# A change to a kernel

A Trainium2 kernel in raw Bass. Each change is traced through the code before it is run; then its result is given, and at the end why.

## The inputs

From the reference program:

~~~python
kernel_name = 'mk_adaln_d2_jaxref_r8_f3b2fb'
~~~

The reference program's inputs, by name, type and shape:

~~~text
L0_attn_x: float32 [2, 1024, 128]
L0_attn_WQ: float32 [128, 128]
L0_attn_WK: float32 [128, 128]
L0_attn_WV: float32 [128, 128]
L0_attn_WO: float32 [128, 128]
L0_ffn_gate_w: float32 [64, 128]
L0_ffn_gate_bias: float32 [64]
L0_ffn_eg_w: float32 [64, 64, 128]
L0_ffn_eu_w: float32 [64, 64, 128]
L0_ffn_ed_w: float32 [64, 128, 64]
L0_ffn_sg_w: float32 [128, 128]
L0_ffn_su_w: float32 [128, 128]
L0_ffn_sd_w: float32 [128, 128]
L0_c: float32 [2, 128]
L0_wmod: float32 [128, 768]
L1_attn_ln0_w: float32 [128]
L1_attn_ln0_b: float32 [128]
L1_attn_ln1_w: float32 [4, 128]
L1_attn_ln1_b: float32 [4, 128]
L1_attn_ln2_w: float32 [4, 128]
L1_attn_ln2_b: float32 [4, 128]
L1_attn_time_decay: float32 [4, 128]
L1_attn_time_first: float32 [4, 128]
L1_attn_tmk: float32 [4, 128]
L1_attn_tmv: float32 [4, 128]
L1_attn_tmr: float32 [4, 128]
L1_attn_Wk: float32 [4, 128, 128]
L1_attn_Wv: float32 [4, 128, 128]
L1_attn_Wr: float32 [4, 128, 128]
L1_attn_Wo: float32 [4, 128, 128]
L1_attn_cmk: float32 [4, 128]
L1_attn_cmr: float32 [4, 128]
L1_attn_Wck: float32 [4, 512, 128]
L1_attn_Wcv: float32 [4, 128, 512]
L1_attn_Wcr: float32 [4, 128, 128]
L1_ffn_gate_w: float32 [128, 8]
L1_ffn_w1: float32 [8, 128, 64]
L1_ffn_w2: float32 [8, 64, 128]
L1_ffn_w3: float32 [8, 128, 64]
L1_c: float32 [2, 128]
L1_wmod: float32 [128, 768]
~~~

## The kernel

This version passes the check below. Parts that the changes do not touch are left out, as marked.

~~~python
import math
from contextlib import ExitStack
import concourse.bass as bass
from concourse import mybir
ALU = mybir.AluOpType
ACT = mybir.ActivationFunctionType
F32 = mybir.dt.float32
BF16 = mybir.dt.bfloat16
AX_X = mybir.AxisListType.X
P = 128
B = 2
S = 1024
# ... lines 13 to 16 left out
H = 16
DK = P // H
HG = 4
NG = B * H // HG
NEG = -1e30
ROWS = 9 * DK
# ... lines 23 to 30 left out
    def sb(self, name, shape, dt=F32):
        return self.ctx.enter_context(self.nc.sbuf_tensor(name, shape, dt))
    def sem(self, name):
        return self.nc.alloc_semaphore(name)
# ... lines 35 to 47 left out
def ln_centre(pe, G, n, src, par=None):
# ... lines 49 to 52 left out
def ln_variance(pe, G, n, par=None):
    par = n % 2 if par is None else par
    pe.wait_ge(G.ln.squared, n + 1)
    if not isinstance(n, int) or n >= 2:
        pe.wait_ge(G.ln.rstd, n - 1)
    pe.matmul(G.bank[2 + par][:, :], G.mean[:, :], G.sq[:, par, :], start=True, stop=True)\
        .then_inc(G.ln.variance, 1)
def ln_square(act, G, n, par=None):
    par = n % 2 if par is None else par
    act.wait_ge(G.ln.centred, n + 1)
    if not isinstance(n, int) or n >= 2:
        act.wait_ge(G.ln.variance, n - 1)
    act.activation(G.sq[:, par, :], G.bank[par][:, :], ACT.Square).then_inc(G.ln.squared, 1)
def ln_rstd(act, G, n, par=None):
    par = n % 2 if par is None else par
    act.wait_ge(G.ln.variance, n + 1)
    if not isinstance(n, int) or n >= 2:
        act.wait_ge(G.ln.scaled, n - 1)
    act.activation(G.rs[:, par, :], G.bank[2 + par][:, :], ACT.Ln, bias=G.eps[:, 0:1])\
        .then_inc(G.ln.logged, 1)
    act.wait_ge(G.ln.logged, n + 1)
    act.activation(G.rs[:, par, :], G.rs[:, par, :], ACT.Exp, scale=-0.5).then_inc(G.ln.rstd, 1)
def ln_scale(dve, G, n, dst, w, par=None):
    par = n % 2 if par is None else par
    dve.wait_ge(G.ln.rstd, n + 1)
    dve.scalar_tensor_tensor(dst, G.bank[par][:, :], w, G.rs[:, par, :], ALU.mult, ALU.mult)\
        .then_inc(G.ln.scaled, 1)
class Global:
    pass
def stage_setup(nc, G, A):
    mem = G.mem
    with ExitStack() as ctx:
        m = Memory(nc, ctx)
        x_tok = m.sb("x_tok", [P, NT, P])
        w_nat = m.sb("w_nat", [P, 4, P])
        wo_sp = m.sb("wo_sp", [P, H, 32])
        gate_nat = m.sb("gate_nat", [64, P])
        vec_rows = m.sb("vec_rows", [46, P])
        c_t = m.sb("c_t", [P, 2, B])
        c_silu = m.sb("c_silu", [P, 2, B])
        wmod = m.sb("wmod", [P, 2, 6, P])
        sign = m.sb("sign", [P, 2, 2, B])
        mag = m.sb("mag", [P, 2, 2, B])
        x_in = [mem.sem(f"x_in{c}") for c in range(NC)]
        w_in, vec_in, c_in = mem.sem("w_in"), mem.sem("vec_in"), mem.sem("c_in")
        const_zero, const_done = mem.sem("const_zero"), mem.sem("const_done")
        centre_done, sp_zero, sp_done = mem.sem("centre_done"), mem.sem("sp_zero"), mem.sem("sp_done")
        silu_done = mem.sem("silu_done")
        x_turned, x_kept = mem.sem("x_turned"), mem.sem("x_kept")
        w_turned, w_kept = mem.sem("w_turned"), mem.sem("w_kept")
        mod_psum, mod_step, mod_done = mem.sem("mod_psum"), mem.sem("mod_step"), mem.sem("mod_done")
        x_d = A["L0_attn_x"].rearrange("b (t p) c -> p (b t) c", p=P)
        with nc.Block() as block:
            @block.sync
            def _(sp):
                for c in range(NC):
                    sp.dma_start(x_tok[:, 4 * c:4 * c + 4, :], x_d[:, 4 * c:4 * c + 4, :]).then_inc(x_in[c], 16)
                for i, name in enumerate(["WQ", "WK", "WV", "WO"]):
                    sp.dma_start(w_nat[:, i, :], A["L0_attn_" + name]).then_inc(w_in, 16)
                sp.dma_start(gate_nat[:, :], A["L0_ffn_gate_w"]).then_inc(w_in, 16)
                sp.dma_start(G.gate1[:, :], A["L1_ffn_gate_w"]).then_inc(vec_in, 16)
                sp.dma_start(G.gate_bias[:, :], A["L0_ffn_gate_bias"].rearrange("(o e) -> o e", o=1)
                             .to_broadcast([P, 64])).then_inc(vec_in, 16)
            @block.scalar
            def _(act):
                for i in range(2):
                    with nc.allow_non_contiguous_dma(reason="two columns of 128"):
                        act.dma_start(c_t[:, i, :], A[f"L{i}_c"].rearrange("b p -> p b")).then_inc(c_in, 16)
                    act.dma_start(wmod[:, i, :, :], A[f"L{i}_wmod"].rearrange("k (j m) -> k j m", j=6))\
                        .then_inc(c_in, 16)
                for v, name in enumerate(VECS):
                    act.dma_start(vec_rows[4 * v:4 * v + 4, :], A["L1_attn_" + name]).then_inc(vec_in, 16)
                for v, name in enumerate(["ln0_w", "ln0_b"]):
                    act.dma_start(vec_rows[44 + v:45 + v, :], A["L1_attn_" + name].rearrange("(o c) -> o c", o=1))\
                        .then_inc(vec_in, 16)
                act.wait_ge(c_in, 64)
                act.activation(c_silu[:, :, :], c_t[:, :, :], ACT.Silu).then_inc(silu_done, 1)
                load_act_set(nc, act, EXP_LN_SET)
                for c in range(1, NC, 2):
                    act.wait_ge(x_turned, c + 1)
                    act.copy(G.x[:, chunk(c)], G.bank[c][:, :]).then_inc(x_kept, 1)
                act.wait_ge(w_turned, 3)
                act.activation(G.decay[:, :], G.bank[6][:, 4 * DECAY:4 * DECAY + 4], ACT.Exp)\
                    .then_inc(w_kept, 1)
            @block.gpsimd
            def _(pool):
                pool.memset(G.ident[:, :], 0.0).then_inc(const_zero, 1)
                pool.memset(G.mask_qk[:, :], 0.0).then_inc(const_zero, 1)
                pool.memset(G.mask_kq[:, :], 0.0).then_inc(const_zero, 1)
                pool.memset(G.den_row[:, :], 0.0).then_inc(const_zero, 1)
                pool.wait_ge(const_zero, 4)
                pool.affine_select(out=G.ident[:, :], in_=G.ident[:, :], compare_op=ALU.not_equal, fill=1.0, base=0,
                                   pattern=[[-1, P]], channel_multiplier=1).then_inc(const_done, 1)
                pool.affine_select(out=G.mask_qk[:, :], in_=G.mask_qk[:, :], compare_op=ALU.is_ge, fill=NEG, base=0,
                                   pattern=[[-1, P]], channel_multiplier=1).then_inc(const_done, 1)
                pool.affine_select(out=G.mask_kq[:, :], in_=G.mask_kq[:, :], compare_op=ALU.is_ge, fill=NEG, base=0,
                                   pattern=[[1, P]], channel_multiplier=-1).then_inc(const_done, 1)
                pool.affine_select(out=G.den_row[:, :].rearrange("p (g r) -> p g r", g=4),
# ... lines 151 to 162 stand in the diff
                dve.wait_ge(w_in, 80)
                dve.wait_ge(sp_zero, 1)
                dve.tensor_copy(wo_sp[:, :, 0:DK], w_nat[:, 3, :].rearrange("p (h d) -> p h d", h=H))\
                    .then_inc(sp_done, 1)
                for c in range(0, NC, 2):
                    dve.wait_ge(x_turned, c + 1)
                    dve.tensor_copy(G.x[:, chunk(c)], G.bank[c][:, :]).then_inc(x_kept, 1)
                dve.wait_ge(w_turned, 1)
                for i in range(2):
                    dve.tensor_copy(G.wqkv[:, i, :].rearrange("p (d h) -> p h d", d=DK),
                                    G.bank[4][:, chunk(i, P)].rearrange("p (h d) -> p h d", h=H))
                dve.tensor_copy(G.wqkv[:, 2, :], G.bank[4][:, chunk(2, P)]).then_inc(w_kept, 1)
                dve.wait_ge(w_turned, 2)
                dve.tensor_copy(G.wo_t[:, :, :], G.bank[5][:, :].rearrange("p (i m) -> p i m", i=4))\
                    .then_inc(w_kept, 1)
                dve.wait_ge(w_turned, 3)
                dve.wait_ge(w_kept, 3)
                dve.tensor_copy(G.vec[:, :], G.bank[6][:, 0:46]).then_inc(w_kept, 1)
                dve.tensor_copy(G.gate0[:, :], G.bank[6][:, 64:128]).then_inc(w_kept, 1)
                dve.tensor_scalar(G.decay[:, :], G.decay[:, :], -1.0, None, ALU.mult).then_inc(w_kept, 1)
                dve.wait_ge(mod_psum, 1)
                dve.tensor_copy(G.mod[:, :, :, :],
                                G.bank[7][:, 0:24].rearrange("p (l j b) -> p l j b", l=2, j=6)).then_inc(mod_step, 1)
                dve.wait_ge(mod_step, 1)
                gates = G.mod[:, :, 2:6:3, :]
                ones = G.mod[:, :, 1:5:3, :]
                dve.tensor_scalar(sign[:, :, :, :], gates, 0.0, 2.0, ALU.is_ge, ALU.mult).then_inc(mod_step, 1)
                for l in range(2):
                    dve.scalar_tensor_tensor(mag[:, l], gates[:, l], -1.0, gates[:, l], ALU.mult, ALU.max)\
                        .then_inc(mod_step, 1)
                dve.tensor_scalar(ones, ones, 1.0, None, ALU.add).then_inc(mod_step, 1)
                dve.wait_ge(mod_step, 5)
                dve.tensor_scalar(mag[:, :, :, :], mag[:, :, :, :], 0.25, None, ALU.max).then_inc(mod_step, 1)
                dve.wait_ge(mod_step, 6)
                for l in range(2):
                    dve.scalar_tensor_tensor(gates[:, l], sign[:, l], -1.0, mag[:, l], ALU.add, ALU.mult)\
                        .then_inc(mod_done, 1)
            @block.tensor
            def _(pe):
                pe.wait_ge(const_done, 4)
                for c in range(NC):
                    pe.wait_ge(x_in[c], 16)
                    for t in range(4):
                        mm = pe.transpose(G.bank[c][:, chunk(t, P)], x_tok[:, 4 * c + t, :], G.ident[:, :])
                    mm.then_inc(x_turned, 1)
                pe.wait_ge(w_in, 80)
                for i in range(3):
                    mm = pe.transpose(G.bank[4][:, chunk(i, P)], w_nat[:, i, :], G.ident[:, :])
                mm.then_inc(w_turned, 1)
                pe.wait_ge(sp_done, 1)
                for g in range(4):
                    mm = pe.transpose(G.bank[5][:, chunk(g, P)],
                                      wo_sp[:, 4 * g:4 * g + 4, :].rearrange("p h r -> p (h r)"), G.ident[:, :])
                mm.then_inc(w_turned, 1)
                pe.wait_ge(vec_in, 16 * (2 + len(VECS) + 2))
                pe.transpose(G.bank[6][:, 0:46], vec_rows[:, :], G.ident[0:46, 0:46])
                pe.transpose(G.bank[6][:, 64:128], gate_nat[:, :], G.ident[0:64, 0:64]).then_inc(w_turned, 1)
                pe.wait_ge(silu_done, 1)
                for l in range(2):
                    for j in range(6):
                        k = (l * 6 + j) * B
                        mm = pe.matmul(G.bank[7][:, k:k + B], wmod[:, l, j, :], c_silu[:, l, :],
                                       start=True, stop=True)
                mm.then_inc(mod_psum, 1)
def stage_qkv(nc, G):
    mem = G.mem
    with ExitStack() as ctx:
        m = Memory(nc, ctx)
        h = m.sb("h_attn", [P, T])
        part = G.part
        rest = m.sb("rest", [P, 2, 2, CH])
        h_step, h_done = mem.sem("h_step"), mem.sem("h_done")
        qk_psum, v_psum, v_kept = mem.sem("qk_psum"), mem.sem("v_psum"), mem.sem("v_kept")
        hi_done, r1_done, mid_done, lo_done = mem.sem("hi_done"), mem.sem("r1_done"), mem.sem("mid_done"), mem.sem("lo_done")
        parts_out = G.parts_out
        v_pad = mem.sem("v_pad")
        sa, ca = G.mod[:, 0, 0, :], G.mod[:, 0, 1, :]
        with nc.Block() as block:
            @block.tensor
            def _(pe):
                def project(c):
                    pe.wait_ge(h_done, c + 1)
                    for i in range(2):
                        if c >= 1:
                            pe.wait_ge(lo_done, 2 * (c - 1) + i + 1)
                        pe.matmul(G.bank[4 + i][:, :], G.wqkv[:, i, :], h[:, chunk(c)], start=True, stop=True)\
                            .then_inc(qk_psum, 1)
                    if c >= 1:
                        pe.wait_ge(v_kept, c)
                    for t in range(4):
                        mm = pe.matmul(G.bank[6][:, chunk(t, P)], h[:, chunk(4 * c + t, P)], G.wqkv[:, 2, :],
                                       start=True, stop=True)
                    mm.then_inc(v_psum, 1)
                ln_centre(pe, G, 0, G.x[:, chunk(0)])
                for c in range(NC):
                    if c + 1 < NC:
                        ln_centre(pe, G, c + 1, G.x[:, chunk(c + 1)])
                    ln_variance(pe, G, c)
                    if c >= 1:
                        project(c - 1)
                project(NC - 1)
            @block.scalar
            def _(act):
                def keep(c):
                    for i in range(2):
                        act.wait_ge(qk_psum, 2 * c + i + 1)
                        if c >= 2:
                            act.wait_ge(parts_out[i][c % 2], (16, 48)[i])
                        act.copy(part[:, i, 0, c % 2, :], G.bank[4 + i][:, :]).then_inc(hi_done, 1)
                    act.wait_ge(v_psum, c + 1)
                    for g in range(4):
                        mm = act.copy(G.va[:, 4 * (c // 2) + g, 4 * (c % 2):4 * (c % 2) + 4, :, 0:DK],
                                      G.bank[6][:, :].rearrange("p (t g h d) -> p g t h d", t=4, g=4, h=4)[:, g])
                    mm.then_inc(v_kept, 1)
                ln_square(act, G, 0)
                for c in range(NC):
                    if c + 1 < NC:
                        ln_square(act, G, c + 1)
                    ln_rstd(act, G, c)
                    if c == 0:
                        act.wait_ge(v_pad, 1)
                    if c >= 1:
                        keep(c - 1)
                keep(NC - 1)
            @block.vector
            def _(dve):
                def split(c):
                    for i in range(2):
                        n = 2 * c + i + 1
                        dve.wait_ge(hi_done, n)
                        dve.tensor_tensor(rest[:, i, c % 2, :], G.bank[4 + i][:, :], part[:, i, 0, c % 2, :],
                                          ALU.subtract).then_inc(r1_done, 1)
                    for i in range(2):
                        n = 2 * c + i + 1
                        dve.wait_ge(r1_done, n)
                        dve.tensor_copy(part[:, i, 1, c % 2, :], rest[:, i, c % 2, :]).then_inc(mid_done, 1)
                    for i in range(2):
                        n = 2 * c + i + 1
                        dve.wait_ge(mid_done, n)
                        dve.tensor_tensor(part[:, i, 2, c % 2, :], rest[:, i, c % 2, :], part[:, i, 1, c % 2, :],
                                          ALU.subtract).then_inc(lo_done, 1)
                for c in range(NC):
                    b = c // 2
                    ln_scale(dve, G, c, h[:, chunk(c)], ca[:, b:b + 1])
                    dve.wait_ge(G.ln.scaled, c + 1)
                    dve.tensor_scalar(h[:, chunk(c)], h[:, chunk(c)], sa[:, b:b + 1], None, ALU.add)\
                        .then_inc(h_done, 1)
                    if c >= 1:
                        split(c - 1)
                split(NC - 1)
            @block.gpsimd
            def _(pool):
                pool.memset(G.va[:, :, :, :, :], 0.0).then_inc(h_step, 1)
                pool.wait_ge(h_step, 1)
                pool.memset(G.va[:, :, :, :, DK:DK + 1], 1.0).then_inc(v_pad, 1)
            @block.sync
            def _(sp):
                def store(c):
                    sp.wait_ge(lo_done, 2 * c + 1)
                    sp.dma_start(G.rows_d[0].rearrange("(a d) h t -> (d h) a t", a=3)[:, :, chunk(c)],
                                 part[:, 0, :, c % 2, :]).then_inc(parts_out[0][c % 2], 16)
                    sp.wait_ge(lo_done, 2 * c + 2)
                    for a in range(3):
                        sp.dma_start(G.rows_d[1].rearrange("(r a d) h t -> a (d h) r t", r=3, a=3)[a][:, :, chunk(c)],
                                     part[:, 1, :, c % 2, :]).then_inc(parts_out[1][c % 2], 16)
                store(0)
                store(1)
                for par in range(2):
                    sp.wait_ge(parts_out[0][par], 16)
                    sp.wait_ge(parts_out[1][par], 48)
                sp.wait_ge(G.ones_done, 1)
                load_group(sp, G, 0)
                store(2)
                store(3)
def load_group(sp, G, g):
    heads, tokens = bass.ds(HG * (g % 4), HG), bass.ds((g // 4) * S, S)
    for r in range(3):
        sp.dma_start(G.qa[3 * DK * r:3 * DK * (r + 1), g % RING, :, :], G.rows_d[0][:, heads, tokens])\
            .then_inc(G.qk_in, 16)
    sp.dma_start(G.ka[0:ROWS, g % RING, :, :], G.rows_d[1][:, heads, tokens]).then_inc(G.qk_in, 16)
def stage_attention(nc, G):
    mem = G.mem
    SCALE = 1.0 / math.sqrt(DK)
    PIECES = [(h, i, k0, min(CH, (i + 1) * P - k0), i if k0 == 0 else 4 + i)
              for h in range(HG) for i in range(8) for k0 in range(0, (i + 1) * P, CH)]
    NP = len(PIECES)
    UNITS = [(c, j, p) for c in range(2) for j in range(4 * c + 4) for p in range(2)]
    NU = len(UNITS)
    NQ = NU // 2
    AHEAD = [6] + [1] * (NU - 1)
    SCHED, at = [], 0
    for u in range(NU):
        k, l = min(NP - at, AHEAD[u]), min(NP - at - min(NP - at, AHEAD[u]), 1)
        SCHED.append((range(at, at + k), range(at + k, at + k + l)))
        at += k + l
    assert at == NP
    PV_C0 = 9
    DEN_C0, OUT_C0 = PV_C0 + 2, PV_C0 + 5
    with ExitStack() as ctx:
        m = Memory(nc, ctx)
        qa, ka, qk_in = G.qa, G.ka, G.qk_in
        va_g = [m.sb(f"va_g{i}", [P, 8, HG, 32]) for i in range(2)]
        pt = m.sb("pt", [P, 4, 2, CH])
        part_max = m.sb("part_max", [P, HG, 12])
        top = m.sb("top", [P, HG, 8])
        neg = m.sb("neg", [P, 3, HG, 8], BF16)
        neg_rest = m.sb("neg_rest", [P, 2, HG, 8])
        neg_t = m.sb("neg_t", [3 * HG * 8, P], BF16)
# ... lines 371 to 383 left out
        def groups(eng, body):
            with eng.Fori(0, NG // 2 - 1) as pair:
                for k in range(2):
                    body(2 * pair + k, k, True)
            body(NG - 2, 0, True)
            body(NG - 1, 1, False)
        with nc.Block() as block:
            @block.sync
            def _(sp):
# ... lines 393 to 404 left out
                with sp.Fori(0, NG - 3) as g:
# ... lines 406 to 411 left out
                with sp.Fori(NG - 3, NG - 1) as g:
                    neg_rows(g + 1)
            @block.gpsimd
            def _(pool):
                for g in range(2):
                    pool.tensor_copy(va_g[g][:, :, :, :], G.va[:, g, :, :, :]).then_inc(v_in, 1)
                with pool.Fori(1, NG // 2) as pair:
                    for k in range(2):
                        g = 2 * pair + k
                        pool.wait_ge(pv_done, NQ * (g - 1))
                        pool.tensor_copy(va_g[k][:, :, :, :],
                                         G.va[:, bass.ds(g, 1), :, :, :].rearrange("p o t h r -> p (o t) h r"))\
                            .then_inc(v_in, 1)
            @block.tensor
            def _(pe):
                def pieces(g, which):
                    for n in which:
                        h, i, k0, nk, _ = PIECES[n]
# ... lines 430 to 435 left out
                        mm = pe.matmul(bank[:, 0:nk], qa[0:ROWS, g % RING, h, chunk(i, P)],
                                       ka[0:ROWS, g % RING, h, k0:k0 + nk], start=True, stop=True)
# ... lines 438 to 441 left out
                def scores(g, u):
# ... lines 443 to 449 left out
                    for k in range(2):
                        out = score_bank[u % 2][:, k, :]
                        diagonal = j >= 4 * c
                        mm = pe.matmul(out[:, 0:n], ka[0:ROWS + 3, g % RING, 2 * p + k, chunk(j, P)],
# ... lines 454 to 458 left out
                def outputs(g, k, q):
                    c, j, _ = UNITS[2 * q]
# ... lines 461 to 467 left out
                    for h in range(HG):
# ... lines 469 to 476 left out
                def turn_neg(g):
                    pe.wait_ge(max_step, 6 * (g + 1))
                    pe.transpose(misc[:, :].bitcast(BF16)[0:3 * HG * 8, 0:P], neg[:, :, :, :].rearrange("p a h t -> p (a h t)"),
# ... lines 480 to 503 left out
            def _(act):
# ... lines 505 to 525 left out
            def _(dve):
# ... lines 527 to 548 left out
                def keep_neg(g):
                    dve.wait_ge(neg_turned, g + 1)
                    dve.wait_ge(neg_in, 48 * g)
                    dve.tensor_copy(neg_t[:, :], misc[:, :].bitcast(BF16)[0:3 * HG * 8, 0:P]).then_inc(neg_kept, 1)
# ... lines 553 to 578 left out
def stage_router(nc, G):
    mem = G.mem
    E, GROUPS, KEEP_GROUPS, TOP = 64, 8, 4, 6
    PER = E // GROUPS
    with ExitStack() as ctx:
# ... lines 584 to 598 left out
        wo_psum, x_new, h_done = mem.sem("wo_psum"), mem.sem("x_new"), mem.sem("h2_done")
# ... lines 600 to 606 left out
        with nc.Block() as block:
            @block.tensor
            def _(pe):
# ... lines 610 to 615 left out
                def logits(c):
                    pe.wait_ge(h_done, c + 1)
# ... lines 618 to 642 left out
            def _(act):
                for c in range(NC):
                    ln_square(act, G, n0 + c)
                    ln_rstd(act, G, n0 + c)
                    act.wait_ge(logit_psum, c + 1)
                    act.activation(score[:, 4 * c:4 * c + 4, :],
                                   G.bank[5][:, 0:4 * E].rearrange("p (t e) -> p t e", t=4), ACT.Exp, scale=-1.0)\
                        .then_inc(exp_done, 1)
            @block.vector
            def _(dve):
# ... lines 653 to 715 left out
                for c in range(NC):
# ... lines 717 to 720 left out
                    dve.tensor_scalar(G.h[:, chunk(c)], G.h[:, chunk(c)], sb_[:, c // 2:c // 2 + 1], None, ALU.add)\
                        .then_inc(h_done, 1)
# ... lines 723 to 727 left out
            def _(sp):
                for c in range(NC):
                    sp.wait_ge(comb_split, 5 * c + 5)
                    sp.dma_start(G.comb_d[:, :, chunk(c)], part[:, c % 2, :, :]).then_inc(comb_out[c % 2], 16)
                for k in range(2):
                    sp.wait_ge(comb_out[k], 16 * NC // 2)
def stage_experts(nc, G, A):
    mem = G.mem
    STEPS = 33
    with ExitStack() as ctx:
# ... lines 738 to 742 left out
        one = m.sb("one", [1, CH], BF16)
# ... lines 744 to 751 left out
        silu_done, gu_done, hid_done = mem.sem("moe_silu_done"), mem.sem("moe_gu_done"), mem.sem("moe_hid_done")
# ... lines 753 to 762 left out
        with nc.Block() as block:
            @block.sync
            def _(sp):
# ... lines 766 to 790 left out
            def _(pool):
                pool.memset(sel6[:, :], 1.0).then_inc(sel_done, 1)
                pool.memset(one[:, :], 1.0).then_inc(sel_done, 1)
                pool.wait_ge(sel_done, 2)
                pool.affine_select(out=sel6[:, 0:64], in_=sel6[:, 0:64], compare_op=ALU.is_ge, fill=0.0, base=2,
                                   pattern=[[0, 64]], channel_multiplier=-1).then_inc(sel_done, 1)
                pool.affine_select(out=sel6[:, 64:P], in_=sel6[:, 64:P], compare_op=ALU.is_ge, fill=0.0, base=-3,
                                   pattern=[[0, 64]], channel_multiplier=1).then_inc(sel_done, 1)
            @block.tensor
            def _(pe):
# ... lines 801 to 810 left out
                def step(s, k, last=False):
                    for c in range(NC):
                        if c == 0:
                            pe.wait_ge(w_kept, s + 1)
                        if before(s, c):
                            pe.wait_ge(silu_done, 4 * s + c)
# ... lines 817 to 847 left out
            def _(act):
                def keep_weights(s, k):
                    act.wait_ge(w_turned, s + 1)
                    if not isinstance(s, int) or s >= 2:
                        act.wait_ge(y_psum, 4 * (s - 1))
                    act.copy(wt[k][:, :, :], t_bank[:, 0:3 * P].rearrange("p (j m) -> p j m", j=3)).then_inc(w_kept, 1)
                def step(s, k, last=False):
                    for c in range(NC):
                        act.wait_ge(g_psum, 4 * s + c + 1)
                        if not isinstance(s, int) or 4 * s + c >= 2:
                            act.wait_ge(gu_done, 4 * s + c - 1)
                        act.activation(sg[:, c % 2, :], g_bank[:, :], ACT.Silu).then_inc(silu_done, 1)
                        if c == 1 and not last:
                            keep_weights(s + 1, 1 - k)
                keep_weights(0, 0)
                steps(act, step)
                load_act_set(nc, act, EXP_LN_SET)
            @block.vector
            def _(dve):
                def step(s, k, last=False):
                    for c in range(NC):
                        n = 4 * s + c
                        dve.wait_ge(silu_done, n + 1)
                        dve.wait_ge(u_psum, n + 1)
                        dve.tensor_tensor(gu[:, c % 2, :], sg[:, c % 2, :], u_bank[:, :], ALU.mult).then_inc(gu_done, 1)
                        dve.wait_ge(gu_done, n + 1)
                        dve.wait_ge(c_psum, n + 1)
                        if not isinstance(s, int) or n >= 4:
                            dve.wait_ge(y_psum, n - 3)
                        dve.tensor_tensor(hid[:, c, :], gu[:, c % 2, :], c_bank[:, :], ALU.mult).then_inc(hid_done, 1)
                steps(dve, step)
                for c in range(NC):
                    dve.wait_ge(y_psum, 4 * (STEPS - 1) + c + 1)
                    dve.scalar_tensor_tensor(G.x[:, chunk(c)], y_bank[c][:, :], G.mod[:, 0, 5, c // 2:c // 2 + 1],
                                             G.x[:, chunk(c)], ALU.mult, ALU.add).then_inc(G.x_l0, 1)
def stage_rwkv_in(nc, G):
    mem = G.mem
    with ExitStack() as ctx:
        m = Memory(nc, ctx)
        h = m.sb("h_mod", [P, T])
        h_done = mem.sem("h3_done")
# ... lines 889 to 893 left out
        with nc.Block() as block:
            @block.tensor
            def _(pe):
                for n, (which, c) in enumerate(CALLS):
                    if which == 1:
                        pe.wait_ge(h_done, c + 1)
                    ln_centre(pe, G, n0 + n, (h if which else G.x)[:, chunk(c)])
                    if n >= 1:
                        ln_variance(pe, G, n0 + n - 1)
                ln_variance(pe, G, n0 + 7)
            @block.scalar
            def _(act):
                for n in range(len(CALLS)):
                    ln_square(act, G, n0 + n)
                    if n >= 1:
                        ln_rstd(act, G, n0 + n - 1)
                ln_rstd(act, G, n0 + 7)
            @block.vector
            def _(dve):
                for n, (which, c) in enumerate(CALLS):
                    bb = c // 2
                    if which == 0:
                        ln_scale(dve, G, n0 + n, h[:, chunk(c)], ca[:, bb:bb + 1])
                        dve.wait_ge(G.ln.scaled, n0 + n + 1)
                        dve.tensor_scalar(h[:, chunk(c)], h[:, chunk(c)], sa[:, bb:bb + 1], None, ALU.add).then_inc(h_done, 1)
                    else:
                        ln_scale(dve, G, n0 + n, G.r[:, chunk(c)], w)
                        dve.wait_ge(G.ln.scaled, n0 + n + 1)
                        dve.tensor_scalar(G.r[:, chunk(c)], G.r[:, chunk(c)], b, None, ALU.add).then_inc(G.r_done, 1)
def stage_rwkv(nc, G, A):
    mem = G.mem
# ... lines 925 to 927 left out
    with ExitStack() as ctx:
# ... lines 929 to 945 left out
        h_step, h_done = mem.sem("rw_h_step"), mem.sem("rw_h_done")
# ... lines 947 to 959 left out
        with nc.Block() as block:
            @block.sync
            def _(sp):
                with sp.Fori(0, LAYERS) as l:
                    sp.wait_ge(w_turned, 4 * l)
                    one = bass.ds(l, 1)
                    for i, name in enumerate(("Wk", "Wv", "Wr", "Wo", "Wcr")):
                        sp.dma_start(raw[:, i, :], A["L1_attn_" + name][one].rearrange("o a c -> (o a) c"))\
                            .then_inc(w_in, 16)
                    sp.dma_start(raw[:, WCK:WCK + 4, :],
                                 A["L1_attn_Wck"][one].rearrange("o (j f) c -> f (o j) c", f=P)).then_inc(w_in, 16)
                    sp.dma_start(raw[:, WCV:WCV + 4, :].rearrange("p j f -> p (j f)"),
                                 A["L1_attn_Wcv"][one].rearrange("o c f -> (o c) f")).then_inc(w_in, 16)
            @block.tensor
            def _(pe):
# ... lines 975 to 1058 left out
            def _(act):
# ... lines 1060 to 1131 left out
            def _(pool):
# ... lines 1133 to 1162 left out
            def _(dve):
                def normed(l, b, q, n, w, bias, hs):
# ... lines 1165 to 1167 left out
                    dve.tensor_scalar(h, h, vv[:, bias:bias + 1], None, ALU.add).then_inc(h_step, 1)
                    dve.wait_ge(h_step, hs + 1)
                    before = hp[:, b, q * CH:(q + 1) * CH]
                    dve.tensor_tensor(diff[:, q, :], h, before, ALU.subtract).then_inc(h_step, 1)
                    dve.wait_ge(h_step, hs + 2)
# ... lines 1173 to 1266 left out
def stage_last(nc, G, A, out):
    mem = G.mem
    E, TOP = 8, 2
    PAIRS = E // 2
    with ExitStack() as ctx:
# ... lines 1272 to 1286 left out
        x_new, h_done = mem.sem("l_x_new"), mem.sem("l_h_done")
# ... lines 1288 to 1291 left out
        cs_done, gs_done, us_done, silu_done, hid_done = (mem.sem(n) for n in ("l_cs_d", "l_gs_d", "l_us_d", "l_silu_d", "l_hid_d"))
# ... lines 1293 to 1298 left out
        with nc.Block() as block:
            @block.sync
            def _(sp):
                for dst, name in ((w1, "w1"), (w3, "w3")):
                    sp.dma_start(dst[:, :, :], A["L1_ffn_" + name].rearrange("e d h -> d e h")).then_inc(w_in, 16)
                sp.dma_start(w2[:, :, :], A["L1_ffn_w2"].rearrange("(p e) h d -> (e h) p d", e=2)).then_inc(w_in, 16)
                sp.wait_ge(split_done, 5)
                sp.dma_start(G.comb1_d[:, :, :], part[:, :, :]).then_inc(comb_out, 16)
                sp.wait_ge(comb_out, 16)
                sp.dma_start(comb6[:, :, :], G.comb1_d.rearrange("(p e) a n -> (e a) p n", e=2)).then_inc(comb_in, 16)
                for c in range(NC):
                    sp.wait_ge(o_kept, c + 1)
                    sp.dma_start(out_d[:, 4 * c:4 * c + 4, :], o_tok[:, 4 * c:4 * c + 4, :]).then_inc(o_out, 16)
                sp.wait_ge(o_out, 16 * NC)
            @block.gpsimd
            def _(pool):
                pool.memset(sel6[:, :], 1.0).then_inc(sel_done, 1)
                pool.wait_ge(sel_done, 1)
                pool.affine_select(out=sel6[:, 0:64], in_=sel6[:, 0:64], compare_op=ALU.is_ge, fill=0.0, base=2,
                                   pattern=[[0, 64]], channel_multiplier=-1).then_inc(sel_done, 1)
                pool.affine_select(out=sel6[:, 64:P], in_=sel6[:, 64:P], compare_op=ALU.is_ge, fill=0.0, base=-3,
                                   pattern=[[0, 64]], channel_multiplier=1).then_inc(sel_done, 1)
            @block.tensor
            def _(pe):
                def logits(c):
                    pe.wait_ge(h_done, c + 1)
# ... lines 1325 to 1369 left out
            def _(act):
                for c in range(NC):
                    ln_square(act, G, n0 + c)
                    ln_rstd(act, G, n0 + c)
                act.wait_ge(shifted, 1)
                act.activation(logit[:, :, :], logit[:, :, :], ACT.Exp).then_inc(exp_done, 1)
                def silu(n):
                    act.wait_ge(gs_done, n + 1)
                    act.activation(sg[:, n % 2, :], gs[:, n % 2, :], ACT.Silu).then_inc(silu_done, 1)
                for n in range(NN):
                    act.wait_ge(c_psum, n + 1)
                    if n >= 2:
                        act.wait_ge(us_done, n - 1)
                    act.copy(cs[:, n % 2, :], G.bank[6][:, :]).then_inc(cs_done, 1)
                    if n >= 1:
                        silu(n - 1)
                silu(NN - 1)
            @block.vector
            def _(dve):
# ... lines 1389 to 1398 left out
                for c in range(NC):
                    ln_scale(dve, G, n0 + c, G.h[:, chunk(c)], cb[:, c // 2:c // 2 + 1])
                    dve.wait_ge(G.ln.scaled, n0 + c + 1)
                    dve.tensor_scalar(G.h[:, chunk(c)], G.h[:, chunk(c)], sb_[:, c // 2:c // 2 + 1], None, ALU.add)\
                        .then_inc(h_done, 1)
# ... lines 1404 to 1434 left out
                def join(n):
                    dve.wait_ge(silu_done, n + 1)
# ... lines 1437 to 1457 left out
def dump(nc, G, out, buf):
    s = G.mem.sem("dumped")
    with nc.Block() as block:
        @block.sync
        def _(sp):
            sp.dma_start(out.rearrange("b s c -> (b s c)").rearrange("(p n) -> p n", p=P), buf).then_inc(s, 16)
            sp.wait_ge(s, 16)
def build(nc, A, out, stop=99):
    G = Global()
    with ExitStack() as ctx:
        mem = G.mem = Memory(nc, ctx)
        psum = ctx.enter_context(nc.psum_tensor("psum", [P, 8, CH], F32))
        G.bank = [psum[:, i, :] for i in range(8)]
        G.pair = [psum[:, 0:2, :], psum[:, 2:4, :]]
        G.ident = mem.sb("ident", [P, P])
        G.identb = mem.sb("identb", [P, P], BF16)
        G.mask_qk = mem.sb("mask_qk", [P, P], BF16)
        G.mask_kq = mem.sb("mask_kq", [P, P], BF16)
        G.den_row = mem.sb("den_row", [P, P])
        G.mean = mem.sb("mean", [P, P])
        G.centre = mem.sb("centre", [P, P])
        G.eps = mem.sb("eps", [P, 1])
        G.x = mem.sb("x", [P, T])
        G.vec = mem.sb("vec", [P, 46])
        G.decay = mem.sb("decay", [P, LAYERS])
        G.mod = mem.sb("mod", [P, 2, 6, B])
        G.gate0 = mem.sb("gate0", [P, 64])
        G.gate1 = mem.sb("gate1", [P, 8])
        G.gate_bias = mem.sb("gate_bias", [P, 64])
        G.wqkv = mem.sb("wqkv", [P, 3, P])
        G.wo_t = mem.sb("wo_t", [P, 4, P])
        G.sq = mem.sb("ln_sq", [P, 2, CH])
        G.rs = mem.sb("ln_rs", [P, 2, CH])
        G.ln = LnSems(mem)
        G.h = mem.sb("h", [P, T])
        G.x_l0, G.r_done = mem.sem("x_l0"), mem.sem("r_done")
        G.ln_count = NC
        G.comb_d = nc.dram_tensor("comb_parts", [64, 3, T], BF16).ap()
        G.psum3 = psum
        G.comb1_d = nc.dram_tensor("comb1_parts", [8, 3, T], BF16).ap()
        G.rows_d = [nc.dram_tensor("rows_q", [3 * DK, H, T], BF16).ap(),
                    nc.dram_tensor("rows_k", [ROWS, H, T], BF16).ap()]
        with ExitStack() as attn:
            m = Memory(nc, attn)
            G.qa = m.sb("qa", [ROWS + 3, RING, HG, S], BF16)
            G.ka = m.sb("ka", [96, RING, HG, S], BF16)
            G.part = m.sb("part", [P, 2, 3, 2, CH], BF16)
            G.parts_out = [[mem.sem(f"parts_out_{n}{par}") for par in range(2)] for n in "qk"]
            G.ones_done = mem.sem("ones_done")
            G.qk_in = mem.sem("qk_in")
            stage_setup(nc, G, A)
            if stop == 0:
                return dump(nc, G, out, G.x[:, :])
            G.o = m.sb("o", [P, 4, T])
            G.va = m.sb("va", [P, NG, 8, HG, 32])
            stage_qkv(nc, G)
            if stop == 1:
                return dump(nc, G, out, G.va[:, 0:2, :, :, :].rearrange("p g t h r -> p (g t h r)"))
            stage_attention(nc, G)
            if stop == 2:
                return dump(nc, G, out, G.o[:, 1, :])
            stage_router(nc, G)
            if stop == 3:
                return dump(nc, G, out, G.x[:, :])
        stage_experts(nc, G, A)
        if stop == 4:
            return dump(nc, G, out, G.x[:, :])
        G.r = mem.sb("r", [P, T])
        stage_rwkv_in(nc, G)
        if stop == 5:
            return dump(nc, G, out, G.r[:, :])
        stage_rwkv(nc, G, A)
        if stop == 6:
            return dump(nc, G, out, G.r[:, :])
        stage_last(nc, G, A, out)
_INS = ['L0_attn_x', 'L0_attn_WQ', 'L0_attn_WK', 'L0_attn_WV', 'L0_attn_WO', 'L0_ffn_gate_w', 'L0_ffn_gate_bias',
        'L0_ffn_eg_w', 'L0_ffn_eu_w', 'L0_ffn_ed_w', 'L0_ffn_sg_w', 'L0_ffn_su_w', 'L0_ffn_sd_w', 'L0_c', 'L0_wmod',
        'L1_attn_ln0_w', 'L1_attn_ln0_b', 'L1_attn_ln1_w', 'L1_attn_ln1_b', 'L1_attn_ln2_w', 'L1_attn_ln2_b',
        'L1_attn_time_decay', 'L1_attn_time_first', 'L1_attn_tmk', 'L1_attn_tmv', 'L1_attn_tmr', 'L1_attn_Wk',
        'L1_attn_Wv', 'L1_attn_Wr', 'L1_attn_Wo', 'L1_attn_cmk', 'L1_attn_cmr', 'L1_attn_Wck', 'L1_attn_Wcv',
        'L1_attn_Wcr', 'L1_ffn_gate_w', 'L1_ffn_w1', 'L1_ffn_w2', 'L1_ffn_w3', 'L1_c', 'L1_wmod']
def kernel(**inputs):
    import numpy as _np
    import concourse.bacc as _bacc
    from concourse.bass_utils import run_bass_kernel_spmd as _run
    nc = _bacc.Bacc("TRN2", target_bir_lowering=False, num_devices=1)
    arrays, aps = {}, {}
    for name in _INS:
        arrays["in_" + name] = _np.ascontiguousarray(inputs[name])
        aps[name] = nc.dram_tensor("in_" + name, arrays["in_" + name].shape, F32, kind="ExternalInput").ap()
    out = nc.dram_tensor("out_x", (B, S, P), F32, kind="ExternalOutput").ap()
    build(nc, aps, out)
    return _run(nc, [arrays], core_ids=[0]).results[0]["out_x"]
~~~

## The check

Each version is built for the chip and then run in the instruction-level simulator with its race detector on. The run must end, and the outputs must be finite and agree with the reference within bounds. A version can fail by a data race, a semaphore race, a deadlock, NaN or inf, wrong values, a read of memory that it has not written, or a refusal by the build. The simulator fills memory that was never written with NaN and refuses most reads of bytes that still belong to an earlier tile.

## Change 1, to the kernel above

~~~diff
--- before.py
+++ after.py
@@ -151,12 +151,12 @@
                                    in_=G.den_row[:, :].rearrange("p (g r) -> p g r", g=4),
                                    compare_op=ALU.not_equal, fill=1.0, base=-DK,
                                    pattern=[[-32, 4], [0, 32]], channel_multiplier=1).then_inc(const_done, 1)
+                pool.memset(G.ka[64:96, :, :, :], 1.0).then_inc(G.ones_done, 1)
             @block.vector
             def _(dve):
                 dve.memset(G.mean[:, :], 1.0 / P).then_inc(centre_done, 1)
                 dve.memset(G.eps[:, :], 1e-5).then_inc(centre_done, 1)
                 dve.memset(wo_sp[:, :, :], 0.0).then_inc(sp_zero, 1)
-                dve.memset(G.ka[64:96, :, :, :], 1.0).then_inc(G.ones_done, 1)
                 dve.wait_ge(const_done, 4)
                 dve.tensor_scalar(G.centre[:, :], G.ident[:, :], -1.0 / P, None, ALU.add).then_inc(centre_done, 1)
                 dve.tensor_copy(G.identb[:, :], G.ident[:, :]).then_inc(centre_done, 1)
~~~

### Trace

1. The diff is one hunk with two edits.
- Added, last line of the gpsimd block of `stage_setup`: `pool.memset(G.ka[64:96, :, :, :], 1.0).then_inc(G.ones_done, 1)`. It touches SBUF tensor `G.ka` `[96, RING, HG, S]` BF16, partitions 64 to 95, and semaphore `ones_done`.
- Removed, vector block: the same memset on `dve`, with its increment of `ones_done`. No wait goes with it.

2. Is the operand legal on GpSimd? `G.ka` comes from `m.sb`, so it is SBUF, not PSUM. The Trainium skill, GPSIMD Engine Reference, lists `memset` among the common operations and gives core k partitions 16k to 16k+15. Partitions 64 to 95 are the whole shares of cores 4 and 5, and the start, 64, is a quadrant boundary. The kernel already issues BF16 Pool memsets (`mask_qk`, `one`), which covers the dtype.

3. Does the free size fit? Each partition holds RING × 4 × 1024 contiguous elements. `RING` is defined in lines left out. The largest printed Pool memset covers `G.va`: NG = 2·16/4 = 8, so 8·8·4·32 = 8192 fp32 elements. With RING = 2 the new memset is 8192 elements; with 3 or 4 it is 12288 or 16384. The slice keeps four dims whose counts are 32, RING, 4 and 1024, and merged it stays at or below 16384 for those values. The Trainium skill does not say what count limit a Pool memset has. This remains a small build risk that the printed lines cannot close.

4. Neighbours on Pool. Before it stand four memsets, `pool.wait_ge(const_zero, 4)` and four `affine_select` on `ident`, `mask_qk`, `mask_kq` and `den_row`. The same skill page warns that consecutive Pool instructions are no barrier between cores. That matters where one instruction reads what the previous one wrote. The new memset reads nothing and writes only `ka`, which none of the eight earlier instructions names. The next Pool instruction, in `stage_qkv`, is `pool.memset(G.va[...], 0.0)`. `G.va` is allocated on `attn` while `G.ka` is still live there, so the bytes are disjoint.

5. Could `ka` alias a setup temporary? `G.ka` is allocated in `build` before `stage_setup` opens its own `ExitStack`. It is live together with `x_tok`, `w_nat`, `wmod` and the rest, so the loads on `sp` and `act` land elsewhere. No buffer grows.

6. Counts of `ones_done`. There was one increment of 1 before and there is one after. The printed waiter is `sp.wait_ge(G.ones_done, 1)` in `stage_qkv`. The value goes 0 to 1 once, on completion of the memset itself, so a single increment meets the wait. The increment is attached to the producing instruction. The Pool page states that completion waits for the writes of all eight cores to land in SBUF.

7. Other writers of the same bytes. ROWS = 9·DK = 9·8 = 72. `load_group` issues `sp.dma_start(G.ka[0:ROWS, g % RING, :, :], ...)`, which writes partitions 0 to 71 and overlaps the memset on 64 to 71. Can the ones land after the K rows? On `sp` the order is `sp.wait_ge(G.ones_done, 1)` then `load_group(sp, G, 0)`, so the slot 0 DMA is issued only after the memset completes. Calls for g = 1, a middle g = 4 and the last g = 7 are not in `stage_qkv`. They sit in the left-out lines 393 to 411 of the `sp` block of `stage_attention`, which the same sequencer reaches after that wait.

8. Readers. `pieces` reads `ka[0:ROWS, ...]`, partitions 0 to 71, which are DMA data. `scores` reads `ka[0:ROWS + 3, ...]`, partitions 0 to 74, so 72 to 74 must hold 1.0 in every ring slot. The memset covers all slots through `:` with the same value as before. The PE waits are left out and the diff does not touch them. Any wait on `qk_in` follows a DMA issued after `ones_done` reached 1, so the chain memset, `sp`, DMA, PE holds whichever engine raises the semaphore. Formerly the DVE also ordered the memset through its later increments. The `ones_done` chain makes that path unnecessary.

9. Deadlock? The memset has no wait of its own. The only Pool wait ahead of it is `const_zero` ≥ 4, met by Pool's own four memsets. `const_done` still reaches 4 from the four selects, which precede the memset, so `dve.wait_ge(const_done, 4)` and `pe.wait_ge(const_done, 4)` are met as before. DVE and Pool share an SBUF port pair under a lock, which can make one block until the other's instruction ends and costs only time.

10. The gap left on DVE. `dve.memset(wo_sp, 0.0)` is now followed by `dve.wait_ge(const_done, 4)` and a `tensor_scalar` from `ident` into `centre`. These share no bytes. The later copy into `wo_sp` still stands behind `dve.wait_ge(sp_zero, 1)`. The `centre_done` increments are unchanged in number.

11. Weighing. No certain fault appeared. The riskiest new access is the Pool write to `ka` partitions 64 to 71 against the K load, closed by `sp.wait_ge(G.ones_done, 1)` ahead of `load_group(sp, G, 0)`. The open point is a build limit on the Pool memset size from step 3, and it looks unlikely. The version is expected to pass.

Verdict before the run: it passes the check (chance of passing: 92 in 100).

### Result

The version failed with a data race.

~~~text
RaceCondition: Serialization hazard (Pool instruction with Q7 core 4 writing SBUF partitions 64-79 then Pool instruction with Q7 core 0 writing SBUF partitions 64-79): the earlier instruction is Pool instruction #13 and engine Pool is only synchronized with Pool instructions through #8 when the current instruction issues; two Q7 cores both reading, or both writing, the same 16 SBUF partitions at the same time can corrupt data and hang the Pool engine (seen on trn2 hardware). Make the Pool engine wait for the earlier instruction's completion before it issues the current one.
Earlier instruction:
I-107 :  PL TensorScalarAffineSelect out=[dt.float32@den_row_set:[[128, 128], [1, 128]]] in=[R[Pool_val_1065353216_108], dt.float32@den_row_set:[[128, 128], [1, 128]]] base=-8 pattern=[[-32, 4], [0, 32]] channel_multiplier=1 compare_op=AluOpType.not_equal fill_value=nan  update:S[const_done]++1
Current instruction:
I-110 :  PL Memset out=[dt.bfloat16@ka_set+1048576:[[16384, 32], [1, 16384]]] mode=Const constant=16256  update:S[ones_done]++1
~~~

## Trying a fix

The message names two Pool writes to SBUF partitions 64-79. The earlier, Pool #13, is the `affine_select` on `den_row`: it starts at partition 0, so core 4 writes them. The current one is the added memset of `G.ka[64:96]`: cores count from its start, 64, so core 0 writes them. Different tensors do not help. Pool's last wait, `const_zero` ≥ 4, precedes the selects, and Pool is synchronized only through #8. The moved line set this off. Pool must see `const_done` reach 4 before the memset. In `stage_qkv` the `G.va` memset starts at partition 0, so core 4 writes 64-79 again. A wait on `ones_done` behind the new memset orders that pair too, without relying on the block's end.

~~~diff
--- before.py
+++ after.py
@@ -152,5 +152,7 @@
                                    compare_op=ALU.not_equal, fill=1.0, base=-DK,
                                    pattern=[[-32, 4], [0, 32]], channel_multiplier=1).then_inc(const_done, 1)
+                pool.wait_ge(const_done, 4)
                 pool.memset(G.ka[64:96, :, :, :], 1.0).then_inc(G.ones_done, 1)
+                pool.wait_ge(G.ones_done, 1)
             @block.vector
             def _(dve):
~~~

The four selects each raise `const_done` once and precede the new wait, so 4 is reached and every select has completed before the memset issues. The memset raises `ones_done` before Pool waits on it, so neither wait can deadlock. Counts and space stay unchanged. What remains is a fault hidden by this one, such as the order of `ka` against its DMA loads, already guarded by the wait on `sp`. That risk looks small. Chance of passing: 93 in 100.

The patched version passed the check.

The run confirms that the patched version passes; it was not run on a chip. `pool.wait_ge(const_done, 4)` supplies the missing order, which cures the fault. The trailing `pool.wait_ge(G.ones_done, 1)` was not tested alone: it guards the `G.va` memset and may add more order than the end of the block already gives.

## Why change 1 failed

Two Q7 cores must not both write, or both read, the same 16 partitions at once, even in different tensors. The rule comes from the message. The Trainium skill, GPSIMD Engine Reference, adds that consecutive Pool instructions are no barrier between cores.

Before the change the selects also ran unwaited, but all start at partition 0 and span 128, so each partition kept one core, and the `ka` memset was on `dve`. The message reports corruption and hangs seen on trn2.

The trace in hindsight. Step 2 went wrong with "Partitions 64 to 95 are the whole shares of cores 4 and 5". It took the fixed mapping as holding for an operand that starts at 64, whereas the cores are counted from the operand's start partition.

Step 4 then closed the neighbour check with "That matters where one instruction reads what the previous one wrote". It compared tensors, not partitions and cores. The printed code showed two signs: every other printed Pool instruction starts at partition 0, and no wait separates the last select from the new memset.

Step 4 cleared the following `G.va` memset by "the bytes are disjoint", the same insufficient test. The patched version puts a wait between that pair; whether the check would report it without that wait is not run.

Step 3's size doubt was no fault. The message shows 16384 elements per partition, so `RING` is 4, and the build accepted it. Step 11 named the K load as the riskiest pair when the select was the one that failed.

To carry over. When an instruction is moved to GpSimd, compare its start partition with those of the Pool instructions before and after it. Where different cores would both write, or both read, the same 16 partitions in the two, check that a wait on the earlier one's completion, an explicit drain or the end of the block stands between them. Disjoint tensors do not close that check.
